# A change to a kernel

A Trainium2 kernel in Tile for eight cores. Each change is traced through the code before it is run; then its result is given, and at the end why.

## The inputs

From the reference program:

~~~python
kernel_name = 'mk_seq_postln_d1_jaxref_r4_5de41b'
~~~

The reference program's inputs, by name, type and shape, before any split over the cores:

~~~text
L0_attn_embedded: bfloat16 [8, 512, 256]
L0_attn_Wq: bfloat16 [256, 256]
L0_attn_bq: bfloat16 [256]
L0_attn_Wk: bfloat16 [256, 256]
L0_attn_bk: bfloat16 [256]
L0_attn_Wv: bfloat16 [256, 256]
L0_attn_bv: bfloat16 [256]
L0_attn_gamma: bfloat16 [256]
L0_attn_beta: bfloat16 [256]
L0_ffn_w1_w: bfloat16 [1024, 256]
L0_ffn_w1_s: bfloat16 [1024]
L0_ffn_w2_w: bfloat16 [1024, 256]
L0_ffn_w2_s: bfloat16 [1024]
L0_ffn_h1_w: bfloat16 [1024, 1024]
L0_ffn_h1_s: bfloat16 [1024]
L0_ffn_h2_w: bfloat16 [1024, 1024]
L0_ffn_h2_s: bfloat16 [1024]
L0_ffn_w3_w: bfloat16 [256, 1024]
L0_ffn_w3_s: bfloat16 [256]
~~~

## The kernel

This version passes the check below.

~~~python
import concourse.bass as bass
from concourse import mybir
from concourse.masks import make_identity
BF = mybir.dt.bfloat16
F32 = mybir.dt.float32
ACT = mybir.ActivationFunctionType
ALU = mybir.AluOpType
AX = mybir.AxisListType
def input_shard_spec():
    return {"L0_attn_embedded": (("core_a", "core_b", "hbm"), None, None)}
def kernel(tc, ins, outs):
    nc = tc.nc
    out = outs[0]
    x_d = ins["L0_attn_embedded"][0]
    SC = 1.0 / float(512.0 ** 0.5)
    EPS = 1e-5
    from contextlib import ExitStack
    with ExitStack() as es:
        cp = es.enter_context(tc.sbuf_pool(name="consts", bufs=1))
        wp = es.enter_context(tc.sbuf_pool(name="weights", bufs=1))
        ap_ = es.enter_context(tc.sbuf_pool(name="acts", bufs=1))
        pp = es.enter_context(tc.sbuf_pool(name="probs", bufs=4))
        tp = es.enter_context(tc.sbuf_pool(name="tmp", bufs=2))
        ps_s = es.enter_context(tc.psum_pool(name="ps_s", bufs=3))
        ps_t = es.enter_context(tc.psum_pool(name="ps_t", bufs=3))
        ps_a = es.enter_context(tc.psum_pool(name="ps_a", bufs=1))
        ps_m = es.enter_context(tc.psum_pool(name="ps_m", bufs=1))
        ET = mybir.EngineType
        es.enter_context(tc.manual_schedule(engines={ET.PE, ET.Activation, ET.DVE, ET.Pool, ET.SP}))
        wz = cp.tile([128, 512], BF, name="wz")
        nc.vector.memset(wz[:], 0.0)
        def warm(n=1):
            wm = ps_m.tile([128, 256], F32, name="mm")
            for _ in range(n):
                nc.tensor.matmul(wm[:], wz[:, 0:128], wz[:, 0:256], start=True, stop=True)
        warm(18)
        wqP = wp.tile([128, 2, 16, 32], BF, name="wqP")
        wkP = wp.tile([128, 2, 16, 32], BF, name="wkP")
        nc.gpsimd.memset(wqP[:], 0.0)
        nc.vector.memset(wkP[:], 0.0)
        def wload(name, d, rows, cols):
            t = wp.tile([128, cols // 128, rows], BF, name=name)
            nc.sync.dma_start_transpose(out=t[:], in_=d)
            return t
        xT = wload("xT", x_d, 512, 256)
        wqT = wload("wqT", ins["L0_attn_Wq"][:, :], 256, 256)
        wkT = wload("wkT", ins["L0_attn_Wk"][:, :], 256, 256)
        wvT = wload("wvT", ins["L0_attn_Wv"][:, :], 256, 256)
        w1T = wload("w1T", ins["L0_ffn_w1_w"][:, :], 1024, 256)
        w2T = wload("w2T", ins["L0_ffn_w2_w"][:, :], 1024, 256)
        h1T = wload("h1T", ins["L0_ffn_h1_w"][:, :], 1024, 1024)
        h2T = wload("h2T", ins["L0_ffn_h2_w"][:, :], 1024, 1024)
        w3T = wload("w3T", ins["L0_ffn_w3_w"][:, :], 256, 1024)
        brow = cp.tile([1, 2, 16, 32], BF, name="brow")
        nc.vector.memset(brow[:], 0.0)
        nc.vector.memset(brow[:, 1, :, 16:17], 1.0)
        nc.scalar.dma_start(out=brow[:, 0, :, 0:16], in_=ins["L0_attn_bq"][:].rearrange("(o h d) -> o h d", o=1, d=16))
        nc.scalar.dma_start(out=brow[:, 1, :, 0:16], in_=ins["L0_attn_bk"][:].rearrange("(o h d) -> o h d", o=1, d=16))
        bvb = cp.tile([128, 256], BF, name="bvb")
        nc.scalar.dma_start(out=bvb[:], in_=ins["L0_attn_bv"][:].partition_broadcast(128))
        x_sb = ap_.tile([128, 4, 256], BF, name="x_sb")
        scr = cp.tile([16, 128], BF, name="scr")
        s1r = cp.tile([128, 1024], BF, name="s1r")
        s2r = cp.tile([128, 1024], BF, name="s2r")
        gam = cp.tile([128, 256], BF, name="gam")
        bet = cp.tile([128, 256], BF, name="bet")
        w3s = cp.tile([128, 256], BF, name="w3s")
        ident = cp.tile([128, 128], BF, name="ident")
        make_identity(nc, ident[:])
        one1 = cp.tile([1, 1], BF, name="one1")
        nc.vector.memset(one1[:], 1.0)
        mps = [cp.tile([128, 4, 32], BF, name="mpad%d" % i) for i in range(4)]
        for m_ in mps:
            nc.vector.memset(m_[:], 0.0)
        vone = cp.tile([128, 32], BF, name="vone")
        nc.vector.memset(vone[:], 0.0)
        nc.vector.memset(vone[:, 16:17], 1.0)
        mhalf = cp.tile([128, 1], F32, name="mhalf")
        nc.vector.memset(mhalf[:], -0.5)
        def padw(P_, T_, eng):
            o, i = P_[:, :, :, 0:16], T_[:].rearrange("p a (h d) -> p a h d", d=16)
            if eng is nc.scalar:
                eng.copy(o, i)
            else:
                eng.tensor_copy(o, i)
        bps = ps_m.tile([128, 8], F32, name="mm")
        for j in range(2):
            for g in range(4):
                nc.tensor.matmul(bps[:, 4 * j + g:4 * j + g + 1],
                                 brow[:, j, 4 * g:4 * g + 4, :].rearrange("p h d -> p (h d)"), one1[:],
                                 start=True, stop=True)
        bcol = cp.tile([128, 8], F32, name="bcol")
        nc.vector.tensor_copy(bcol[:], bps[:])
        scol = cp.tile([128, 16], F32, name="scol")
        def mk_scol():
            sps = ps_m.tile([128, 16], BF, name="mm")
            nc.tensor.transpose(sps[:], scr[:], ident[0:16, 0:16])
            nc.vector.tensor_copy(scol[:], sps[:])
        qT = ap_.tile([128, 4, 512], BF, name="qT")
        kT = ap_.tile([128, 4, 512], BF, name="kT")
        qA = ap_.tile([128, 4, 512], BF, name="qA")
        vF = ap_.tile([128, 4, 16, 32], BF, name="vF")
        vZ = ap_.tile([128, 4, 16, 32], BF, name="vZ")
        nc.gpsimd.memset(vF[:], 0.0)
        nc.gpsimd.memset(vF[:, :, :, 16:17], 1.0)
        nc.gpsimd.memset(vZ[:], 0.0)
        nc.gpsimd.dma_start(out=x_sb[:], in_=x_d.rearrange("(t p) c -> p t c", p=128))
        nc.gpsimd.dma_start(out=s1r[:], in_=ins["L0_ffn_w1_s"][:].partition_broadcast(128))
        nc.gpsimd.dma_start(out=s2r[:], in_=ins["L0_ffn_w2_s"][:].partition_broadcast(128))
        for i, n in enumerate(["h1_s", "h2_s"]):
            nc.gpsimd.dma_start(out=scr[8 * i:8 * i + 8, :], in_=ins["L0_ffn_" + n][:].rearrange("(a b) -> a b", b=128))
        nc.gpsimd.dma_start(out=gam[:], in_=ins["L0_attn_gamma"][:].partition_broadcast(128))
        nc.gpsimd.dma_start(out=bet[:], in_=ins["L0_attn_beta"][:].partition_broadcast(128))
        nc.gpsimd.dma_start(out=w3s[:], in_=ins["L0_ffn_w3_s"][:].partition_broadcast(128))
        def proj_qk(dst, wP, j, g, pool, nm, eng):
            p = pool.tile([128, 512], F32, name=nm)
            for a in range(2):
                nc.tensor.matmul(p[:], wP[:, a, 4 * g:4 * g + 4, :].rearrange("p h d -> p (h d)"), xT[:, a, :],
                                 start=(a == 0), stop=(a == 1))
            bias = bcol[:, 4 * j + g:4 * j + g + 1]
            if eng is nc.scalar:
                nc.scalar.activation(dst[:, g, :], p[:], ACT.Identity, bias=bias)
            else:
                nc.vector.tensor_scalar(out=dst[:, g, :], in0=p[:], scalar1=bias, scalar2=None, op0=ALU.add)
        def proj_half(dst, wP, j, g, f):
            c = slice(256 * f, 256 * f + 256)
            p = ps_t.tile([128, 256], F32, name="st")
            for a in range(2):
                nc.tensor.matmul(p[:], wP[:, a, 4 * g:4 * g + 4, :].rearrange("p h d -> p (h d)"), xT[:, a, c],
                                 start=(a == 0), stop=(a == 1))
            nc.scalar.activation(dst[:, g, c], p[:], ACT.Identity, bias=bcol[:, 4 * j + g:4 * j + g + 1])
        def proj_v(kt):
            p = ps_t.tile([128, 256], F32, name="st")
            for a in range(2):
                nc.tensor.matmul(p[:], xT[:, a, kt * 128:(kt + 1) * 128], wvT[:, a, :], start=(a == 0), stop=(a == 1))
            vr = tp.tile([128, 256], BF, name="vr")
            nc.scalar.copy(vr[:], p[:])
            h = lambda t: t.rearrange("p (h d) -> p h d", d=16)
            nc.gpsimd.tensor_tensor(out=vZ[:, kt, :, 0:16], in0=h(vr[:]), in1=h(bvb[:]), op=ALU.add)
            nc.gpsimd.tensor_copy(vF[:, kt, :, 0:16], vZ[:, kt, :, 0:16])
        def s_head(u, hh):
            g, qt = divmod(u, 4)
            r = slice(32 * hh, 32 * hh + 32)
            s = ps_s.tile([128, 512], F32, name="s")
            nc.tensor.matmul(s[:], qT[r, g, qt * 128:(qt + 1) * 128], kT[r, g, :], start=True, stop=True)
            nc.vector.tensor_reduce(out=mps[u % 4][:, hh, 16:17], in_=s[:], axis=AX.X, op=ALU.max, negate=True)
        def q_part(u):
            g, qt = divmod(u, 4)
            c = slice(qt * 128, qt * 128 + 128)
            p = ps_m.tile([128, 128], F32, name="mm")
            nc.tensor.matmul(p[:], mps[u % 4][:].rearrange("p h d -> p (h d)"), ident[:], start=True, stop=False)
            nc.tensor.matmul(p[:], ident[:], qT[:, g, c], start=False, stop=True)
            nc.scalar.copy(qA[:, g, c], p[:])
        avs = [None] * 4
        Ps = {}
        def t_head(u, hh):
            g, qt = divmod(u, 4)
            c = slice(qt * 128, qt * 128 + 128)
            if hh == 0:
                Ps[u] = pp.tile([128, 4, 4, 128], BF, name="P")
            r = slice(32 * hh, 32 * hh + 32)
            st = ps_t.tile([128, 4, 128], F32, name="st")
            for kt in range(4):
                nc.tensor.matmul(st[:, kt, :], kT[r, g, kt * 128:(kt + 1) * 128], qA[r, g, c], start=True, stop=True)
            nc.scalar.activation(Ps[u][:, hh], st[:], ACT.Exp, scale=SC)
        def quad(si, u, hs):
            tiles = []
            for i in si:
                uu, hh = divmod(i, 4)
                g, qt = divmod(uu, 4)
                r = slice(32 * hh, 32 * hh + 32)
                s_ = ps_s.tile([128, 512], F32, name="s")
                nc.tensor.matmul(s_[:], qT[r, g, qt * 128:(qt + 1) * 128], kT[r, g, :], start=True, stop=True)
                tiles.append((uu, hh, s_))
            if hs:
                g, qt = divmod(u, 4)
                c = slice(qt * 128, qt * 128 + 128)
                if hs[0] == 0:
                    Ps[u] = pp.tile([128, 4, 4, 128], BF, name="P")
                sts = [ps_t.tile([128, 4, 128], F32, name="st") for _ in hs]
                for kt in range(4):
                    for hh, st in zip(hs, sts):
                        r = slice(32 * hh, 32 * hh + 32)
                        nc.tensor.matmul(st[:, kt, :], kT[r, g, kt * 128:(kt + 1) * 128], qA[r, g, c], start=True, stop=True)
                for hh, st in zip(hs, sts):
                    nc.scalar.activation(Ps[u][:, hh], st[:], ACT.Exp, scale=SC)
            for uu, hh, s_ in tiles:
                nc.vector.tensor_reduce(out=mps[uu % 4][:, hh, 16:17], in_=s_[:], axis=AX.X, op=ALU.max, negate=True)
        Pms = {}
        def mask(u):
            g, qt = divmod(u, 4)
            Pms[u] = pp.tile([128, 4, 128], BF, name="Pm")
            nc.gpsimd.affine_select(out=Pms[u][:], in_=Ps[u][:, :, qt, :], pattern=[[0, 4], [-1, 128]],
                                    compare_op=ALU.is_ge, fill=0.0, base=0, channel_multiplier=1)
        def av_part(u):
            g, qt = divmod(u, 4)
            if qt == 0:
                avs[g] = ps_a.tile([128, 512], F32, name="av")
            av = avs[g]
            c = slice(qt * 128, qt * 128 + 128)
            P, Pm = Ps.pop(u), Pms.pop(u)
            mms = [(kt, "F" if kt > qt else "1", False) for kt in range(4)] + [(qt, "Z", True)]
            for n, (kt, w, masked) in enumerate(mms):
                for hh in range(4):
                    r = slice(32 * hh, 32 * hh + 32)
                    W = vone[:] if w == "1" else (vF if w == "F" else vZ)[:, kt, 4 * g + hh, :]
                    nc.tensor.matmul(av[r, c], W, Pm[:, hh, :] if masked else P[:, hh, kt, :],
                                     start=(n == 0), stop=(n == 4), skip_group_check=True)
        x1 = ap_.tile([128, 4, 256], BF, name="x1")
        x1T = ap_.tile([128, 2, 512], BF, name="x1T")
        xb = ap_.tile([128, 4, 256], F32, name="xb")
        def stats(src):
            st6 = tp.tile([128, 6], F32, name="st6")
            mv = tp.tile([128, 2], F32, name="mv")
            rs = tp.tile([128, 1], F32, name="rs")
            nc.vector.bn_stats(st6[:], src)
            nc.vector.bn_aggr(mv[:], st6[:])
            nc.vector.tensor_scalar(out=rs[:], in0=mv[:, 1:2], scalar1=EPS, scalar2=None, op0=ALU.add)
            nc.gpsimd.tensor_tensor(out=rs[:], in0=rs[:], in1=mhalf[:], op=ALU.pow)
            return mv, rs
        def z_steps(g):
            fast = g > 0
            T = {}
            def tr():
                T["zt"] = tp.tile([128, 16, 32], F32, name="zt")
                nc.vector.transpose(out=T["zt"][:], in_=avs[g][:].rearrange("p (t j) -> p j t", j=16))
            def rec():
                T["rd"] = tp.tile([128, 16, 1], F32, name="rd")
                nc.vector.reciprocal(T["rd"][:], T["zt"][:, :, 16:17])
            eng = nc.vector if fast else nc.gpsimd
            def mul():
                T["y"] = tp.tile([128, 16, 16], F32, name="y")
                eng.tensor_tensor(out=T["y"][:], in0=T["zt"][:, :, 0:16], in1=T["rd"][:].to_broadcast([128, 16, 16]), op=ALU.mult)
                T["yf"] = T["y"][:].rearrange("p j d -> p (j d)")
            def add():
                eng.tensor_tensor(out=T["yf"], in0=T["yf"], in1=x_sb[:, g, :], op=ALU.add)
            def mkstats(key, nm):
                def bn():
                    T["st6"] = tp.tile([128, 6], F32, name="st6")
                    nc.vector.bn_stats(T["st6"][:], T[key])
                def agg():
                    T["mv"] = tp.tile([128, 2], F32, name="mv")
                    nc.vector.bn_aggr(T["mv"][:], T["st6"][:])
                def rs():
                    T["rs"] = tp.tile([128, 1], F32, name="rs")
                    nc.vector.tensor_scalar(out=T["rs"][:], in0=T["mv"][:, 1:2], scalar1=EPS, scalar2=None, op0=ALU.add)
                    nc.gpsimd.tensor_tensor(out=T["rs"][:], in0=T["rs"][:], in1=mhalf[:], op=ALU.pow)
                def nmr():
                    T["nm"] = tp.tile([128, 1], F32, name="nm")
                    nc.vector.scalar_tensor_tensor(out=T["nm"][:], in0=T["mv"][:, 0:1], scalar=-1.0, in1=T["rs"][:],
                                                   op0=ALU.mult, op1=ALU.mult)
                return [bn, agg, rs] + ([nmr] if nm else [])
            def yn():
                T["yn"] = tp.tile([128, 256], F32, name="yn")
                T["ynf"] = T["yn"][:]
            def n1f():
                yn()
                nc.vector.scalar_tensor_tensor(out=T["ynf"], in0=T["yf"], scalar=T["mv"][:, 0:1], in1=gam[:],
                                               op0=ALU.subtract, op1=ALU.mult)
            def n2f():
                nc.vector.scalar_tensor_tensor(out=T["ynf"], in0=T["ynf"], scalar=T["rs"][:], in1=xb[:, g, :],
                                               op0=ALU.mult, op1=ALU.add)
            def n3f():
                nc.vector.tensor_scalar(out=x1[:, g, :], in0=T["ynf"], scalar1=T["mv"][:, 0:1], scalar2=T["rs"][:],
                                        op0=ALU.subtract, op1=ALU.mult)
            def n1s():
                yn()
                nc.scalar.activation(T["ynf"], T["yf"], ACT.Identity, bias=T["nm"][:], scale=T["rs"][:])
            def n2s():
                nc.gpsimd.tensor_tensor(out=T["ynf"], in0=T["ynf"], in1=gam[:], op=ALU.mult)
                nc.gpsimd.tensor_tensor(out=T["ynf"], in0=T["ynf"], in1=xb[:, g, :], op=ALU.add)
            def n3s():
                nc.scalar.activation(x1[:, g, :], T["ynf"], ACT.Identity, bias=T["nm"][:], scale=T["rs"][:])
            def pt():
                T["p"] = ps_m.tile([128, 2, 128], BF, name="mm")
                for a in range(2):
                    nc.tensor.transpose(T["p"][:, a, :], x1[:, g, a * 128:(a + 1) * 128], ident[:])
            def cp_():
                nc.scalar.copy(x1T[:, :, g * 128:(g + 1) * 128], T["p"][:])
            def nop():
                pass
            N = [nop]
            if fast:
                return ([tr, rec, mul, add] + mkstats("yf", False) + N + [n1f, n2f] + mkstats("ynf", False) + N * 2
                        + [n3f] + N * 3 + [pt, cp_])
            return ([tr, rec, mul, add] + N * 3 + mkstats("yf", True)[:3] + N + mkstats("yf", True)[3:] + N + [n1s, n2s] + N * 4
                    + mkstats("ynf", True)[:3] + N + mkstats("ynf", True)[3:] + N + [n3s] + N * 4 + [pt, cp_])
        hA = ap_.tile([128, 8, 512], BF, name="hA")
        hB = ap_.tile([128, 8, 512], BF, name="hB")
        mine = ap_.tile([128, 4, 256], BF, name="mine")
        w1S = wp.tile([128, 2, 1024], BF, name="w1S")
        w2S = wp.tile([128, 2, 1024], BF, name="w2S")
        def l1(tk, ots, pool, nm):
            w = tk.stop - tk.start
            n = len(ots)
            T = {}
            def mm():
                T["ab"] = pool.tile([128, 2, n, w], F32, name=nm)
                for j, W in enumerate((w1S, w2S)):
                    for i, ot in enumerate(ots):
                        for a in range(2):
                            nc.tensor.matmul(T["ab"][:, j, i, :], W[:, a, ot * 128:ot * 128 + 128], x1T[:, a, tk],
                                             start=(a == 0), stop=(a == 1))
            def act():
                T["t"] = tp.tile([128, n, w], F32, name="si", bufs=3)
                nc.scalar.activation(T["t"][:], T["ab"][:, 0], ACT.Tanh, scale=0.5)
            def dve():
                T["u"] = tp.tile([128, n, w], F32, name="su", bufs=3)
                nc.vector.scalar_tensor_tensor(out=T["u"][:], in0=T["t"][:], scalar=1.0, in1=T["ab"][:, 0],
                                               op0=ALU.add, op1=ALU.mult)
            def pool_():
                nc.vector.scalar_tensor_tensor(out=hA[:, ots[0]:ots[0] + n, tk], in0=T["ab"][:, 1], scalar=0.5, in1=T["u"][:],
                                               op0=ALU.mult, op1=ALU.mult)
            return [mm, act, dve, pool_]
        def hid(f, src, W, dst, so, o2):
            tk = slice(f * 256, f * 256 + 256)
            p = ps_t.tile([128, 2, 256], F32, name="st")
            for i in range(2):
                ot = 2 * o2 + i
                for k in range(8):
                    nc.tensor.matmul(p[:, i, :], W[:, k, ot * 128:ot * 128 + 128], src[:, k, tk], start=(k == 0), stop=(k == 7))
            for i in range(2):
                ot = 2 * o2 + i
                nc.scalar.activation(dst[:, ot, tk], p[:, i, :], ACT.Gelu, scale=scol[:, so + ot:so + ot + 1])
        hP = ap_.tile([128, 8, 256], BF, name="hP")
        def hid_pre(g, q):
            p = ps_s.tile([128, 2, 128], F32, name="s") if g == 0 else ps_t.tile([128, 2, 128], F32, name="st")
            for i in range(2):
                for k in range(8):
                    nc.tensor.matmul(p[:, i, :], h1T[:, k, (2 * q + i) * 128:(2 * q + i) * 128 + 128],
                                     hA[:, k, 128 * g:128 * g + 128], start=(k == 0), stop=(k == 7))
            nc.vector.tensor_copy(hP[:, 2 * q:2 * q + 2, 128 * g:128 * g + 128], p[:])
        def hid_g(g, q, pool, nm):
            tk = slice(128 * g, 128 * g + 128)
            p = pool.tile([128, 2, 128], F32, name=nm)
            for i in range(2):
                for k in range(8):
                    nc.tensor.matmul(p[:, i, :], h2T[:, k, (2 * q + i) * 128:(2 * q + i) * 128 + 128],
                                     hB[:, k, tk], start=(k == 0), stop=(k == 7))
            for i in range(2):
                ot = 2 * q + i
                nc.scalar.activation(hA[:, ot, tk], p[:, i, :], ACT.Gelu, scale=scol[:, 8 + ot:9 + ot])
        def gelu_pre(q):
            for ot in (2 * q, 2 * q + 1):
                nc.scalar.activation(hB[:, ot, 0:256], hP[:, ot, :], ACT.Gelu, scale=scol[:, ot:ot + 1])
        w3S = wp.tile([128, 8, 256], BF, name="w3S")
        def w3_mm(o, g, ks):
            if ks[0] == 0:
                nc.tensor.matmul(o[:], ident[:], x1[:, g, :], start=True, stop=False)
            for k in ks:
                nc.tensor.matmul(o[:], hA[:, k, g * 128:g * 128 + 128], w3S[:, k, :], start=False, stop=(k == 7))
        def w3_fin(os_, gs):
            st6 = [tp.tile([128, 6], F32, name="st6") for _ in gs]
            mv = [tp.tile([128, 2], F32, name="mv") for _ in gs]
            rs = [tp.tile([128, 1], F32, name="rs") for _ in gs]
            R = range(len(gs))
            for i in R:
                nc.vector.bn_stats(st6[i][:], os_[i][:])
            for i in R:
                nc.vector.bn_aggr(mv[i][:], st6[i][:])
            for i in R:
                nc.vector.tensor_scalar(out=rs[i][:], in0=mv[i][:, 1:2], scalar1=EPS, scalar2=None, op0=ALU.add)
            for i in R:
                nc.gpsimd.tensor_tensor(out=rs[i][:], in0=rs[i][:], in1=mhalf[:], op=ALU.pow)
            for i in R:
                nc.vector.tensor_scalar(out=mine[:, gs[i], :], in0=os_[i][:], scalar1=mv[i][:, 0:1], scalar2=rs[i][:],
                                        op0=ALU.subtract, op1=ALU.mult)
        every = ap_.tile([128, 8, 4, 256], BF, name="every")
        def send(g0, n):
            dst = every[:, :, g0:g0 + n, :]
            with tc.collective(replica_groups=[list(range(8))], shared_outs=[dst], sems=1) as cc:
                (recv,) = cc.sems
                cc.remote_dma_broadcast_einops(dst.rearrange("p r t c -> p r (t c)"),
                                               mine[:, g0:g0 + n, :].rearrange("p t c -> p (t c)"),
                                               remote_sem=recv, repeat="R p f -> S p R f")
                cc.wait_inc(recv, 16, acquire=[dst])
            for g in range(g0, g0 + n):
                nc.sync.dma_start(out=out[:, 128 * g:128 * g + 128, :].rearrange("r p c -> p r c"), in_=every[:, :, g, :])
        padw(wqP, wqT, nc.vector)
        padw(wkP, wkT, nc.vector)
        proj_qk(qT, wqP, 0, 0, ps_s, "s", nc.scalar)
        p0 = ps_t.tile([128, 512], F32, name="st")
        for a in range(2):
            nc.tensor.matmul(p0[:], wkP[:, a, 0:4, :].rearrange("p h d -> p (h d)"), xT[:, a, :], start=(a == 0), stop=(a == 1))
        nc.vector.tensor_scalar(out=kT[:, 0, 0:256], in0=p0[:, 0:256], scalar1=bcol[:, 4:5], scalar2=None, op0=ALU.add)
        nc.scalar.activation(kT[:, 0, 256:512], p0[:, 256:512], ACT.Identity, bias=bcol[:, 4:5])
        for hh in range(4):
            s_head(0, hh)
        proj_v(0)
        for hh in range(4):
            s_head(1, hh)
            if hh == 1:
                q_part(0)
                proj_v(1)
        s_head(2, 0)
        s_head(2, 1)
        later = [[] for _ in range(64 + 40)]
        for i, kt in ((0, 2), (2, 3)):
            later[i].append(lambda kt=kt: proj_v(kt))
        for i, g, d in ((1, 1, 1), (10, 2, 3), (24, 3, 3)):
            for n in range(4):
                dst, wP, j, f = (kT, wkP, 1, n) if n < 2 else (qT, wqP, 0, n - 2)
                later[i + d * n].append(lambda dst=dst, wP=wP, j=j, g=g, f=f: proj_half(dst, wP, j, g, f))
        later[22].append(mk_scol)
        for q in range(16):
            j, a, hf = q // 8, (q // 4) % 2, q % 4
            later[8 + 2 * q].append(lambda j=j, a=a, c=slice(256 * hf, 256 * hf + 256): nc.gpsimd.tensor_tensor(
                out=(w1S, w2S)[j][:, a, c], in0=(w1T, w2T)[j][:, a, c], in1=(s1r, s2r)[j][:, c], op=ALU.mult))
        for g in range(4):
            later[12 * g].append(lambda g=g: nc.gpsimd.tensor_tensor(
                out=xb[:, g, :], in0=x_sb[:, g, :], in1=bet[:], op=ALU.add))
        def fold3(k):
            nc.gpsimd.tensor_tensor(out=w3S[:, k, :], in0=w3T[:, k, :], in1=w3s[:], op=ALU.mult)
        zend = []
        for g in range(4):
            base = 16 * g + 18
            st = z_steps(g)
            while (base + len(st) - 2) % 4 != 2:
                st.insert(-2, lambda: None)
            for i, f in enumerate(st):
                later[base + i].append(f)
            zend.append(base + i)
        for k, s0 in enumerate((56, 57, 59, 60, 62, 63, 65, 66)):
            g, p = divmod(k, 4)
            for i, f in enumerate(l1(slice(128 * g, 128 * g + 128), [2 * p, 2 * p + 1], ps_s, "s")):
                later[s0 + i].append(f)
        for p, s0 in enumerate((67, 69, 70, 71)):
            later[s0].append(lambda p=p: hid_pre(0, p))
        last = 72
        assert len(later) > max(zend)
        WARM = (0, 0)
        for u in range(18):
            for d in range(2):
                i0 = 4 * u + 2 * d + 10
                if WARM[0] <= u < WARM[1]:
                    warm(2)
                quad([i for i in (i0, i0 + 1) if i < 64], u, [2 * d, 2 * d + 1] if u < 16 else [])
                if d == 0 and u + 1 < 16:
                    q_part(u + 1)
                if d == 1 and u < 16:
                    mask(u)
                if d == 1 and 1 <= u <= 16:
                    av_part(u - 1)
                for f in later[4 * u + 2 * d] + later[4 * u + 2 * d + 1]:
                    f()
        for l in later[72:last]:
            for f in l:
                f()
        fl = [f for l in later[max(last, 72):] for f in l]
        def nxt(n):
            for _ in range(n):
                if fl:
                    fl.pop(0)()
        def l1g(g, p, pool=ps_s, nm="s"):
            for f in l1(slice(128 * g, 128 * g + 128), [2 * p, 2 * p + 1], pool, nm):
                f()
        for q in range(4):
            hid_pre(1, q)
            gelu_pre(q)
            nxt((4, 3, len(fl) - 2, 0)[q])
        for p in range(4):
            l1g(2, p, *((ps_s, "s") if p < 3 else (ps_t, "st")))
        nxt(99)
        for k in range(8):
            fold3(k)
        for o2 in range(4):
            hid(0, hB, h2T, hA, 8, o2)
            l1g(3, o2)
        def w3_all(g):
            o = ps_s.tile([128, 256], F32, name="s")
            w3_mm(o, g, range(8))
            w3_fin([o], [g])
            send(g, 1)
        w3_all(0)
        for o2 in range(4):
            hid(1, hA, h1T, hB, 0, o2)
        w3_all(1)
        for q in range(4):
            hid_g(2, q, ps_t, "st")
        hid_g(3, 0, ps_t, "st")
        w3_all(2)
        for q in range(1, 4):
            hid_g(3, q, ps_t, "st")
        w3_all(3)
~~~

## The check

Each version is built for the chip and then run in the instruction-level simulator with its race detector on. The run must end, and the outputs must be finite and agree with the reference within bounds. A version can fail by a data race, a semaphore race, a deadlock, NaN or inf, wrong values, a read of memory that it has not written, or a refusal by the build. The simulator fills memory that was never written with NaN and refuses most reads of bytes that still belong to an earlier tile. Tile gives a tile its slot at its first write; tiles of one tag take their slots in the order in which the code first writes them, while other ready work may be reordered; a deadlock over slots is found when the kernel is built.

## Change 1, to the kernel above

~~~diff
--- before.py
+++ after.py
@@ -283,8 +283,8 @@
             if fast:
                 return ([tr, rec, mul, add] + mkstats("yf", False) + N + [n1f, n2f] + mkstats("ynf", False) + N * 2
                         + [n3f] + N * 3 + [pt, cp_])
-            return ([tr, rec, mul, add] + N * 3 + mkstats("yf", True)[:3] + N + mkstats("yf", True)[3:] + N + [n1s, n2s] + N * 4
-                    + mkstats("ynf", True)[:3] + N + mkstats("ynf", True)[3:] + N + [n3s] + N * 4 + [pt, cp_])
+            return ([tr, rec, mul, add] + N * 3 + mkstats("yf", True)[:3] + N + mkstats("yf", True)[3:] + N + [n1s, n2s] + N * 3
+                    + mkstats("ynf", True)[:3] + N + mkstats("ynf", True)[3:] + N + [n3s] + N * 2 + [pt, cp_])
         hA = ap_.tile([128, 8, 512], BF, name="hA")
         hB = ap_.tile([128, 8, 512], BF, name="hB")
         mine = ap_.tile([128, 4, 256], BF, name="mine")
@@ -312,6 +312,29 @@
                 nc.vector.scalar_tensor_tensor(out=hA[:, ots[0]:ots[0] + n, tk], in0=T["ab"][:, 1], scalar=0.5, in1=T["u"][:],
                                                op0=ALU.mult, op1=ALU.mult)
             return [mm, act, dve, pool_]
+        def l1e(tk, ots, pool, nm):
+            n, w = len(ots), tk.stop - tk.start
+            T = {}
+            def mm():
+                T["ab"] = pool.tile([128, 2, n, w], F32, name=nm)
+                for j, W in enumerate((w1S, w2S)):
+                    for i, ot in enumerate(ots):
+                        for a in range(2):
+                            nc.tensor.matmul(T["ab"][:, j, i, :], W[:, a, ot * 128:ot * 128 + 128], x1T[:, a, tk],
+                                             start=(a == 0), stop=(a == 1))
+            def ev():
+                T["c"] = tp.tile([128, 2, n, w], BF, name="eab", bufs=2)
+                nc.scalar.copy(T["c"][:], T["ab"][:])
+            def act():
+                T["t"] = tp.tile([128, n, w], BF, name="et", bufs=2)
+                nc.scalar.activation(T["t"][:], T["c"][:, 0], ACT.Tanh, scale=0.5)
+            def pool_():
+                T["u"] = tp.tile([128, n, w], BF, name="eu", bufs=2)
+                nc.gpsimd.tensor_scalar(out=T["u"][:], in0=T["t"][:], scalar1=0.5, scalar2=0.5, op0=ALU.mult, op1=ALU.add)
+                nc.gpsimd.tensor_tensor(out=T["u"][:], in0=T["u"][:], in1=T["c"][:, 0], op=ALU.mult)
+            def dve():
+                nc.vector.tensor_tensor(out=hA[:, ots[0]:ots[0] + n, tk], in0=T["c"][:, 1], in1=T["u"][:], op=ALU.mult)
+            return [mm, ev, act, pool_, dve]
         def hid(f, src, W, dst, so, o2):
             tk = slice(f * 256, f * 256 + 256)
             p = ps_t.tile([128, 2, 256], F32, name="st")
@@ -329,7 +352,7 @@
                 for k in range(8):
                     nc.tensor.matmul(p[:, i, :], h1T[:, k, (2 * q + i) * 128:(2 * q + i) * 128 + 128],
                                      hA[:, k, 128 * g:128 * g + 128], start=(k == 0), stop=(k == 7))
-            nc.vector.tensor_copy(hP[:, 2 * q:2 * q + 2, 128 * g:128 * g + 128], p[:])
+            (nc.scalar.copy if g == 0 else nc.vector.tensor_copy)(hP[:, 2 * q:2 * q + 2, 128 * g:128 * g + 128], p[:])
         def hid_g(g, q, pool, nm):
             tk = slice(128 * g, 128 * g + 128)
             p = pool.tile([128, 2, 128], F32, name=nm)
@@ -411,6 +434,7 @@
                 out=xb[:, g, :], in0=x_sb[:, g, :], in1=bet[:], op=ALU.add))
         def fold3(k):
             nc.gpsimd.tensor_tensor(out=w3S[:, k, :], in0=w3T[:, k, :], in1=w3s[:], op=ALU.mult)
+        E0, H0, E1 = (44, 46, 48, 50), (55, 57, 59, 61), (56, 58, 60, 62)
         zend = []
         for g in range(4):
             base = 16 * g + 18
@@ -420,12 +444,14 @@
             for i, f in enumerate(st):
                 later[base + i].append(f)
             zend.append(base + i)
-        for k, s0 in enumerate((56, 57, 59, 60, 62, 63, 65, 66)):
-            g, p = divmod(k, 4)
-            for i, f in enumerate(l1(slice(128 * g, 128 * g + 128), [2 * p, 2 * p + 1], ps_s, "s")):
+        for p, s0 in enumerate(E0):
+            for d, f in zip((0, 0, 1, 2, 4), l1e(slice(0, 128), [2 * p, 2 * p + 1], ps_s, "s")):
+                later[s0 + d].append(f)
+        for p, s0 in enumerate(H0):
+            later[s0].append(lambda p=p: hid_pre(0, p))
+        for p, s0 in enumerate(E1):
+            for i, f in enumerate(l1(slice(128, 256), [2 * p, 2 * p + 1], ps_s, "s")):
                 later[s0 + i].append(f)
-        for p, s0 in enumerate((67, 69, 70, 71)):
-            later[s0].append(lambda p=p: hid_pre(0, p))
         last = 72
         assert len(later) > max(zend)
         WARM = (0, 0)
~~~

### Trace

1. The hunks, in order.
 - `z_steps`, slow return (g = 0 only): the second run of nops goes from `N * 4` to `N * 3`, and the run before `[pt, cp_]` from `N * 4` to `N * 2`. This moves the g = 0 write of `x1T`.
 - New `l1e`: PSUM tile from a passed pool, new `tp` tags `eab`, `et`, `eu` (bufs=2), output to `hA`.
 - `hid_pre`: for g == 0 the evacuation into `hP` moves from VectorE to ScalarE.
 - New tuples `E0, H0, E1 = (44, 46, 48, 50), (55, 57, 59, 61), (56, 58, 60, 62)`.
 - Scheduling into `later`: group 0 uses `l1e` at E0 with offsets (0, 0, 1, 2, 4), `hid_pre(0, p)` goes to H0, group 1 uses `l1` at E1. The old slots 56 to 66 and 67 to 71 go away.

2. Length of the new slow list. `[tr, rec, mul, add]` gives 4; `N * 3` gives 7; `bn, agg, rs` 10; a nop 11; `nmr` 12; a nop 13; `n1s, n2s` 15; `N * 3` 18; three stats 21; a nop 22; `nmr` 23; a nop 24; `n3s` 25; `N * 2` 27; `pt, cp_` 29. For g = 0, `base = 16 * g + 18` is 18. The loop `while (base + len(st) - 2) % 4 != 2` tests 45 % 4 = 1, inserts one nop before the last two, then tests 46 % 4 = 2 and stops. The length is 30, so `pt` is in `later[46]` and `cp_` in `later[47]`. The old list had 32 entries and was padded to 34, with `pt` at 50 and `cp_` at 51.

3. The other groups, fast list: 4 + 3 + 1 + 2 + 3 + 2 + 1 + 3 + 2 = 21. For g = 1, base is 34: 53 % 4 = 1, one nop is inserted, so `pt` is at 54 and `cp_` at 55. That list is unchanged.

4. Is `x1T[:, a, 0:128]` written before the first E0 matmul? The zip places, for p = 0 with s0 = 44: `mm` at 44, `ev` at 44, `act` at 45, `pool_` at 46, `dve` at 48. For p = 1: `mm` and `ev` at 46, `act` 47, `pool_` 48, `dve` 50. For p = 2: `mm` at 48. For p = 3: `mm` at 50, `dve` at 54.
 The only write of columns 0 to 127 of `x1T` is `nc.scalar.copy(x1T[:, :, g * 128:(g + 1) * 128], T["p"][:])` with g = 0, which sits in `later[47]`. So p = 0 at 44 and p = 1 at 46 are traced before it.

5. Could the order of the walk rescue this? The loop runs `for f in later[4 * u + 2 * d] + later[4 * u + 2 * d + 1]`. At u = 11, d = 0 it runs 44 then 45; at u = 11, d = 1 it runs 46 then 47. Thus `mm` of p = 0 is called one whole `quad` earlier than `cp_`. Within the second visit, `later[46]` holds `pt` (appended first, in the z loop) and then `mm`, `ev` of p = 1, and only afterwards does `later[47]` call `cp_`. The order of the calls is fixed Python.

6. Could dependency tracking make the matmul wait? A read traced before any write has no producer, so no read-after-write edge exists; `cp_` would instead be held behind the read. `tc.manual_schedule` lists all five engines, so the code order stands for PE as well. No earlier statement writes `x1T`: it is made by `ap_.tile([128, 2, 512], BF, name="x1T")`, with no memset, and the groups g = 1, 2, 3 write other columns and later (55 or after). The tile does not even have a slot at that point, since that comes with its first write. The read therefore meets bytes that this tile never wrote, on every schedule.

7. Other operands of the same matmul: `w1S` and `w2S` are folded at `later[8 + 2 * q]`, q up to 15, hence the last at 38, before 44. These close. The PSUM tile `[128, 2, 2, 128]` F32 is 2 * 2 * 128 * 4 = 2048 bytes, one bank, the same size as the other `s` tiles. Groups inside it are sequential pairs with start on a = 0, and finished columns are not added to again, so clearing the bits of the bank does no harm.

8. Engines in `l1e`. `ev` reads PSUM on ScalarE and writes SBUF, which is allowed. `pool_` on GpSimd reads only `T["t"]` and `T["c"]`, both SBUF, so the rule that GpSimd cannot touch PSUM (the Trainium skill, PSUM page) is kept. `dve` multiplies two SBUF bf16 tiles that start on partition 0, in the same quadrant. The algebra, b * a * (0.5 * tanh(a / 2) + 0.5), equals the old 0.5 * b * (tanh(a / 2) + 1) * a.

9. Do two slots of `eab` suffice? p = 0 is last read at 48 (`dve`), p = 2 first writes at 48 with its `ev`. In `later[48]` the p loop appends p = 0's `dve` before p = 2's `mm` and `ev`. Likewise p = 1's `dve` at 50 precedes p = 3's `ev` at 50. The release is traced before the reuse, so no cycle follows. `eu` and `et` are shorter-lived.

10. H0 and E1. The last E0 `dve` is at 54 and `hid_pre(0, 0)` is at 55, so `hA` columns 0 to 127 would be written by then. E1 begins at 56, after g = 1's `cp_` at 55. `hP` for g = 0 is written on ScalarE and read by `gelu_pre` after the loop. The last E1 `l1` step is 62 + 3 = 65, under 72.

11. Space: `eab` 1024 bytes, `et` and `eu` 512 each, twice, adds 4 KiB per partition. Large tiles such as `h1T`, `h2T` and `every` (16 KiB each) and the rest come to about 185 KiB, well below the roughly 208 KiB usable.

12. Weighing: slots, engines, `hP` and E1 close. The E0 matmuls of p = 0 and p = 1 read `x1T` columns 0 to 127 at 44 and 46, while the only write comes at 47. The removal of three nops and one fewer pad moved `cp_` from 51 only to 47, short of 44. This is certain on every schedule and comes before any arithmetic effect; NaN in the products would be its consequence. The forecast is a read of memory that was never written.

Verdict before the run: it reads memory that it has not written, or goes out of bounds (chance of passing: 3 in 100).

### Result

The version read memory that it had not written, or went out of bounds.

~~~text
concourse.bass_interp.WorkerFailure: Worker process crashed during simulation: 1 (exit code 1), 2 (exit code 1), 3 (exit code 1), 4 (exit code 1), 5 (exit code 1), 6 (exit code 1), 7 (exit code 1), 8 (exit code 1)
Worker 1 raised RuntimeError: Attempt to read data for sbuf tensor x1T_229 (id: 43) accessed memory that's uninitialized
(The other workers' errors are in this exception's `raised`, and on stderr.)
~~~

## Trying a fix

Steps 4 to 6 found this fault. The message's x1T_229 (worker 1; all eight crashed) is `x1T`: E0 reads it at 44 and 46, before `cp_` at 47. Repair: E0 from 48; its last `dve` then falls at 58, so H0 must follow that write of `hA`.

~~~diff
--- before.py
+++ after.py
@@ -435,5 +435,5 @@
         def fold3(k):
             nc.gpsimd.tensor_tensor(out=w3S[:, k, :], in0=w3T[:, k, :], in1=w3s[:], op=ALU.mult)
-        E0, H0, E1 = (44, 46, 48, 50), (55, 57, 59, 61), (56, 58, 60, 62)
+        E0, H0, E1 = (48, 50, 52, 54), (60, 62, 64, 66), (56, 58, 60, 62)
         zend = []
         for g in range(4):
~~~

`cp_` at 47 now precedes the first E0 `mm` at 48, and `dve` at 58 precedes `hid_pre` at 60. E1 and `hid_pre` together hold at most three `s` tiles, each freed in time; `hP` is full by 66. `eab` still turns over with `dve` before the next `ev`, at 52 and 54. The remaining risk is the extra bf16 rounding in `l1e`, which the early failure hid; it is probably within the bounds. Chance of passing: 90 in 100.

The patched version passed the check.

The run confirms that reading `x1T` from 48 cures the fault, and that the bf16 path agrees within bounds; the patched version was not run on a chip. It gives up part of the advance: E0 starts four slots later, H0 five. The forecast's "`hP` is full by 66" is false: only columns 0 to 127 are, and `hid_pre(1, q)` fills the rest after the loop. Shortening the slow list further would be another place.

## Why change 1 failed

In straight code, a matmul operand needs a writer earlier in the code order; a write called later cannot serve it. The rule comes from the fixed call order and the check's stated handling of unwritten memory. In the kernel before the change, `cp_` sat at 51 and the first `l1` at 56, five slots after it. A chip (not run) would multiply whatever bytes lay there into `hA` for p = 0 and p = 1, giving wrong values.

The trace in hindsight. Steps 2 and 4 decided it, and both counts hold on recount. In step 1, "the second run of nops" holds only where a single `N` is not counted as a run; with those counted it is the fourth on that return. Step 7 is false in "the same size as the other `s` tiles": the `[128, 2, 128]` tile of `hid_pre` and the `[128, 256]` tile of `w3_all` are 1024 bytes, against 2048. Step 8 is false in "reads only `T["t"]` and `T["c"]`": the second instruction of `pool_` also reads `T["u"]`, which is in SBUF too, so its conclusion stands. Step 6 rested on unseen builder behaviour for `manual_schedule`; the message settles that the unwritten read occurred. The patched version supports the clearances of steps 8 and 11, and that of step 10 for E1. The E0 and H0 slots that steps 9 and 10 cleared were replaced, so its pass does not test them; the offsets of `l1e` and the two `eab` slots stayed as they were.

To carry over. When a change moves a consumer earlier in a hand-numbered schedule, recompute the producer's slot from the list length, including any padding loop, and compare it with the consumer's first slot.
